# A change to a kernel

A Trainium2 kernel in raw Bass. Each change is traced through the code before it is run; then its result is given, and at the end why.

## The inputs

From the reference program:

~~~python
kernel_name = 'mk_decoder_postln_d1_seqx_r8_e7f242'
~~~

The reference program's inputs, by name, type and shape:

~~~text
x: float32 [32, 128, 128]
ctx_1024: float32 [32, 77, 128]
L0_attn_Wq: float32 [128, 128]
L0_attn_bq: float32 [128]
L0_attn_Wk: float32 [128, 128]
L0_attn_bk: float32 [128]
L0_attn_Wv: float32 [128, 128]
L0_attn_bv: float32 [128]
L0_attn_Wo: float32 [128, 128]
L0_attn_bo: float32 [128]
L0_xattn_W_Q: float32 [16, 128, 64]
L0_xattn_W_K: float32 [16, 128, 64]
L0_xattn_W_V: float32 [16, 128, 64]
L0_xattn_W_O: float32 [1024, 128]
L0_ffn_Wr: float32 [128, 8]
L0_ffn_W1: float32 [8, 128, 512]
L0_ffn_b1: float32 [8, 512]
L0_ffn_W2: float32 [8, 512, 128]
L0_ffn_b2: float32 [8, 128]
~~~

## The kernel

This version passes the check below. Parts that the changes do not touch are left out, as marked.

~~~python
from collections import namedtuple
from contextlib import ExitStack
import concourse.bass as bass
from concourse import mybir
ALU = mybir.AluOpType
ACT = mybir.ActivationFunctionType
AX = mybir.AxisListType
F32 = mybir.dt.float32
F32R = mybir.dt.float32r
BF16 = mybir.dt.bfloat16
I32 = mybir.dt.int32
P = 128
B = 32
PAIRS = B // 2
KEYS = 77
HEADS = 16
DK = 64
HK = HEADS * KEYS
CH = -(-HK // P)
HKP = CH * P
E = 8
F = 512
FC = F // P
EPS = 1e-5
SELF_SCALE = -1.0 / 8.0
CROSS_SCALE = 1.0 / 8.0
ROW = P + E
RING_BANKS = 4
PHASES = 4
KEYS_MAIN = 64
KEYS_REST = KEYS - KEYS_MAIN
REST = 8 * KEYS_REST
GROUPS = [(0, 4), (4, 8), (8, CH)]
def early_heads(phase):
    return range(0, 8) if phase % 2 == 0 else range(8, 16)
def units_of(phase):
    units = [(("P2T", 1, g), "post") for g in range(3)]
    units += [("QK", "prep"), ("V", "prep"), (("AV2", 1), "post")]
    if phase == 0:
        units += [(("rest first", u), "first pair") for u in range(4)] + [(("VO first", u), "first pair") for u in range(4)]
    units += [(("VO", u), "values") for u in range(2)]
    if phase == 3:
        units += [(("A", h), "A first") for h in range(8)]
    heads = [(("A", h), "A even" if phase % 2 == 0 else "A odd") for h in early_heads(phase)]
    units += heads[0:3] + [(("P2T", 0, g), "cross") for g in range(3)] + [("x2T", "post")]
    units += heads[3:6] + [(("AV2", 0), "cross")]
    if phase in (1, 2):
        units += [(("rest", u), "rest 1" if phase == 1 else "rest 2") for u in range(2 * phase - 2, 2 * phase)]
    units += heads[6:8] + [(("VO", u), "values") for u in range(2, 4)] + [("LG", "post")]
    while len(units) % RING_BANKS:
        units.append((("none", len(units)), None))
    return units
def runs(stage, q):
    if stage == "prep":
        return -1 <= q < PAIRS - 1
    if stage == "cross":
        return 0 <= q < PAIRS
    if stage == "post":
        return 1 <= q <= PAIRS
    if stage == "ahead":
        return q % 2 == 0 and -2 <= q < PAIRS - 2
    if stage == "main keys":
        return -2 <= q < PAIRS - 2
    if stage == "A first":
        return q == -1
    if stage == "A even":
        return q % 2 == 0 and 0 <= q < PAIRS - 2
    if stage == "A odd":
        return q % 2 == 1 and -1 <= q < PAIRS - 2
    if stage == "values":
        return 0 <= q < PAIRS - 1
    if stage == "first pair":
        return q == 0
    if stage == "rest 1":
        return q % PHASES == 1 and 1 <= q < PAIRS - 4
    if stage == "rest 2":
        return q % PHASES == 2 and 2 <= q < PAIRS - 4
    return False
UNITS = [units_of(phase) for phase in range(PHASES)]
SLOT = [{name: k for k, (name, _) in enumerate(units)} for units in UNITS]
A_SLOT = (0, 1, 0, 2)
At = namedtuple("At", "p first nth turn")
TOKENS = B * P
TOPK = max(4, -(-2 * TOKENS // E))
SB = TOPK // P
NONE = float(TOKENS)
VALUES_BY_DVE = (1,)
FIRST_HEADS_BY_DVE = (1, 3, 5, 7)
LAST_BY_POOL = (1, 3, 5)
WARM = 12
ROUNDS = 15
FOUR = 0x40800000
NBIT = 21
def answer_shift(r):
    return 2 * (ROUNDS - 1 - r) - NBIT
LEFTS = sum(answer_shift(r) > 0 for r in range(ROUNDS))
def shifted_four(r):
    k = answer_shift(r)
    v = FOUR << k & 0xFFFFFFFF if k >= 0 else FOUR >> -k
    return v - (1 << 32) if v >> 31 else v
def clip(n, most):
    return max(0, min(n, most)) if isinstance(n, int) else n
def bank_of(at, name):
    return SLOT[at.first % PHASES][name] % RING_BANKS
def step_before(at):
    return At(at.p - 1, at.first - 1, None, at.turn)
def fills_before(at, name):
    bank = bank_of(at, name)
    phase = at.first % PHASES
    total = sum(runs(stage, q) for q in range(-2, at.first) for k, (_, stage) in enumerate(UNITS[q % PHASES])
                if k % RING_BANKS == bank)
    total += sum(runs(stage, at.first) for k, (_, stage) in enumerate(UNITS[phase][:SLOT[phase][name]])
                 if k % RING_BANKS == bank)
    if at.turn is not None:
        each = sum(runs(stage, q) for q in range(1, 1 + PHASES) for k, (_, stage) in enumerate(UNITS[q % PHASES])
                   if k % RING_BANKS == bank)
        total = each * at.turn + total
    return total
def by_act(c):
    return 2 if c == B // 4 - 1 else 4 - (c % 2 == 0)
def wait(eng, sem, count):
    if isinstance(count, int) and count <= 0:
        return
    eng.wait_ge(sem, count)
def wait_apart(eng, sem, count, passed):
    wait(eng, sem, count)
    if not isinstance(count, int):
        eng.sem_inc(passed, 1)
def attention_steps(eng, step):
    def at(p, first, nth, turn=None):
        step(At(p, first, nth, turn))
    for p in range(-2, 1):
        at(p, p, (p + 1) // 2)
    with eng.Fori(0, (PAIRS - 4) // PHASES) as i:
        for k in range(1, 1 + PHASES):
            at(PHASES * i + k, k, 2 * i + (k + 1) // 2, i)
    for p in range(PAIRS - 3, PAIRS + 1):
        at(p, p, (p + 1) // 2)
def decoder_layer(nc, x, ctx_1024, ctx_rest, WqWkWo, Wv, bqkv, bo, W_Q, W_K, W_V, W_O, Wr, W1, b1, W2, b2, out):
    ctx = ExitStack()
    with ctx:
        def sb(name, shape, dt=F32):
            return ctx.enter_context(nc.sbuf_tensor(name, shape, dt))
        def sem(name):
            return ctx.enter_context(nc.semaphore(name))
        PS = ctx.enter_context(nc.psum_tensor("PS", [P, 8, 512], F32))
        ring = [PS[:, 3 + k, :] for k in range(RING_BANKS)]
        small = PS[:, 7, :]
        ident = sb("ident", [P, P])
        ones = sb("ones", [P, P])
        mhalf = sb("mhalf", [P, 2])
        wv = sb("wv", [P, P])
        brow = sb("brow", [1, P + E * P])
        bcol = sb("bcol", [P, 3])
        bq = sb("bq", [P, 1])
        shared1 = sb("shared1", [P, 3 * SB * ROW])
        xg = shared1[:, :].rearrange("p (b s n) -> p b s n", b=3, s=SB)
        won = sb("won", [P, HEADS // 2, P])
        wT = sb("wT", [P, 3, P])
        wvo = sb("wvo", [P, 2, P])
        wheadsT = sb("wheadsT", [P, 3, HEADS // 2, P])
        with ExitStack() as attention:
            def part(name, shape, dt=F32):
                return attention.enter_context(nc.sbuf_tensor(name, shape, dt))
            halves = [part(f"heads_{k}", [P, 2 * HEADS, P], F32R) for k in ("hi", "lo")]
            cT = [part(f"cT_{k}", [P, 4 * KEYS], F32R) for k in ("hi", "lo")]
            cmain = [part(f"cmain_{k}", [P, 2, 2 * KEYS_MAIN], F32R) for k in ("hi", "lo")]
            VOeven = part("VOeven", [P, 2 * HKP])
        MT = [t[:, 0:HEADS, :] for t in halves]
        NN = [t[:, HEADS:2 * HEADS, :] for t in halves]
        fin = sb("fin", [P, B, P])
        w1 = sb("w1", [P, E, F])
        w2 = sb("w2", [P, E, FC, P])
        wr = sb("wr", [P, E])
        b1T = sb("b1T", [P, E * FC])
        b2b = sb("b2b", [P, E, P])
        xboth = [sb(f"xboth{k}", [P, 2, 2, P]) for k in range(2)]
        xin = [t[:, 0, :, :] for t in xboth]
        xT = [t[:, 1, :, :] for t in xboth]
        cin = sb("cin", [P, 4 * KEYS])
        crin = sb("crin", [P, REST])
        crest = [sb(f"crest_{k}", [P, REST], F32R) for k in ("hi", "lo")]
        stage = sb("stage", [REST, 2, 4 * P])
        xbo = sb("xbo", [P, 2, P])
        qT = sb("qT", [P, 2, P])
        kT = sb("kT", [P, 2, P])
        vs = sb("vs", [P, 2, P])
        smin = sb("smin", [P, 2])
        pself = sb("pself", [P, 2, P])
# ... lines 190 to 207 left out
        pn = sb("pn", [P, 2, HKP])
        ye = pn[:, :, :].rearrange("p e n -> p (e n)")[:, 0:2 * TOPK].rearrange("p (b s d) -> p b s d", b=2, s=SB)
        pT = sb("pT", [P, 2, HKP])
        xeT = pT[:, 0, 0:TOPK]
        first_rest = pT[0:REST, 1, 0:8 * P].rearrange("p (u n) -> p u n", u=2)
# ... lines 213 to 235 left out
        three = sb("three", [P, 4], I32)
        shifts = sb("shifts", [P, ROUNDS], I32)
        pattern = sb("pattern", [P, ROUNDS + 1, 4], I32)
# ... lines 239 to 241 left out
        before = sb("before", [P, P], BF16)
# ... lines 243 to 273 left out
        consts = sem("consts")
# ... lines 275 to 329 left out
        thrb_full = sem("thrb_full")
        taken_done = sem("taken_done")
        prefix_full = sem("prefix_full")
        onehot_done = sem("onehot_done")
        tokens_done = sem("tokens_done")
        list_full = sem("list_full")
        idx_done = sem("idx_done")
        gathered = [[sem(f"gathered{b}_{h}") for h in range(SB)] for b in range(3)]
        xeT_full = sem("xeT_full")
        xeT_done = sem("xeT_done")
        hid_full = sem("hid_full")
        hid_done = sem("hid_done")
        ye_full = sem("ye_full")
        ye_added = sem("ye_added")
        ye_done = sem("ye_done")
        cleared = sem("cleared")
        scattered = [sem(f"scattered{k}") for k in range(2)]
        fin_x = sem("fin_x")
        landed_in = [sem(f"landed_in{c}") for c in range(B // 4)]
        landed_added = sem("landed_added")
        last_by_pool = sem("last_by_pool")
        fin_var = sem("fin_var")
        fin_rstd = sem("fin_rstd")
        fin_shifted = sem("fin_shifted")
        fin_done = sem("fin_done")
        fin_pool = sem("fin_pool")
        fin_dve = sem("fin_dve")
        out_done = sem("out_done")
        table = nc.dram_tensor("table", [TOKENS, ROW], F32, kind="Internal").ap()
        spread = [nc.dram_tensor(f"spread{e}", [TOKENS, P], F32, kind="Internal").ap() for e in range(E)]
        rest = nc.dram_tensor("rest", [PAIRS // PHASES, 2 * PHASES, HEADS, KEYS_REST, P], F32, kind="Internal").ap()
        rest_pairs = rest.rearrange("r (q e) (c h) k d -> (r q) (h k) e c d", e=2, c=2)
        to_clear = [t.rearrange("(q p e) d -> q p (e d)", q=PAIRS, p=P) for t in spread]
        def ring_wait_free(eng, at, name):
            wait(eng, free[bank_of(at, name)], fills_before(at, name))
        def ring_wait_full(eng, at, name):
            wait(eng, full[bank_of(at, name)], fills_before(at, name) + 1)
        def ring_wait_copied(eng, at, name):
            wait(eng, free[bank_of(at, name)], fills_before(at, name) + 1)
        HID_BANKS = (5, 6)
        CONSTS = 21
        SETUP = [("M", g) for g in range(4)] + [("fold", 0)] + [("N", g) for g in range(4)]
        SETUP_BANK = [0, 1, 2, 0, 1, 2, 0, 1, 2]
        FOLD = SETUP.index(("fold", 0))
        N_FIRST = FOLD + 1
        def setup_wait_copied(eng, k):
            if k in DVE_UNITS:
                eng.wait_ge(setup_dve, DVE_UNITS.index(k) + 1)
            else:
                eng.wait_ge(setup_act, ACT_UNITS.index(k) + 1)
        def setup_copy(k, copy):
            kind, g = SETUP[k]
            src = PS[:, SETUP_BANK[k], :]
            if kind == "fold":
                copy(wvo[:, :, :].rearrange("p a b -> p (a b)"), src[:, 0:2 * P], 1.0)
            else:
                hi, lo = [t.rearrange("p (b i a) d -> p b a i d", a=2, i=4)[:, g // 2, g % 2, :, :]
                          for t in (MT if kind == "M" else NN)]
                copy((hi, lo), src.rearrange("p (i d) -> p i d", d=P), CROSS_SCALE if kind == "M" else 1.0)
        ACT_UNITS = list(range(len(SETUP)))
        DVE_UNITS = [k for k, (kind, _) in enumerate(SETUP) if kind in "MN"]
        def values_pair(at):
            return (at.first + 1) % 2
        def heads_by_dve(at, h):
            return at.first == -1 and h % 8 in FIRST_HEADS_BY_DVE
        def head_copy(at, h, copy):
            name = ("A", h)
            odd = A_SLOT[(at.first // 2 * 2 + 3) % PHASES]
            if at.first % 2:
                odd = A_SLOT[(at.first + 2) % PHASES]
            src = ring[bank_of(at, name)][:, 0:4 * KEYS].rearrange("p (q e k) -> p q e k", q=2, e=2)
            dst = A.rearrange("p (s e) n -> p s e n", e=2)[:, 0:3:odd, :, h * KEYS:(h + 1) * KEYS]
            if odd == 1:
                dst = A.rearrange("p (s e) n -> p s e n", e=2)[:, 0:2, :, h * KEYS:(h + 1) * KEYS]
            copy(name, dst, src)
        def halves_of(at, name, copy):
            kind, u = name
            to = VO[0 if kind == "VO first" else values_pair(at)]
            src = ring[bank_of(at, name)]
            rows = slice(KEYS_MAIN * (u // 2), KEYS_MAIN * (u // 2 + 1))
            for e in range(2):
                copy(name, src[KEYS_MAIN * e:KEYS_MAIN * (e + 1), :],
                     to[rows, e, 4 * (u % 2):4 * (u % 2) + 4, :].rearrange("p c d -> p (c d)"), e == 1)
# ... lines 413 to 417 left out
        def _(sp):
# ... lines 419 to 447 left out
            def store_first_rest(at, first, last):
                for u in range(4):
                    ring_wait_copied(sp, at, ("rest first", u))
                for b in range(first, last):
                    for half, rows in enumerate((stage, first_rest)):
                        sp.dma_start(rest[0][b, 8 * half:8 * half + 8, :, :].rearrange("h k d -> k h d"),
                                     rows[KEYS_REST * b:KEYS_REST * (b + 1), :, :].rearrange("k u (h d) -> k (u h) d", d=P)
# ... lines 455 to 492 left out
                    store_rest(at, 1)
            sp.wait_ge(consts, 18)
            attention_steps(sp, step)
            sp.dma_start(w1[:, :, :], W1).then_inc(w1_in, 16)
            sp.dma_start(w2[:, :, :, :], W2).then_inc(w2_in, 16)
            for k in range(2):
                sp.wait_ge(stored[k], 16 * PAIRS // 2)
            sp.wait_ge(gates_done, 2)
            by_token = table.rearrange("(t b) d -> t b d", t=P)
            sp.dma_start(by_token[:, :, P:ROW], gates[:, :, :]).then_inc(gates_stored, 16)
            sp.dma_start(fin[:, :, :], by_token[:, :, 0:P]).then_inc(fin_x, 16)
            for e in range(E):
                sp.wait_ge(scattered[e % 2], 16 * SB * (e // 2 + 1))
                rows = spread[e].rearrange("(t b) d -> t b d", t=P)
                for c in range(B // 4):
                    if e:
                        sp.wait_ge(landed_added, B // 4 * (e - 1) + c + 1)
                    sp.dma_start(landed[:, 4 * c:4 * c + 4, :], rows[:, 4 * c:4 * c + 4, :]).then_inc(landed_in[c], 16)
            for c in range(B // 4):
                sp.wait_ge(fin_done, sum(by_act(k) for k in range(c + 1)))
                sp.wait_ge(fin_pool, c // 2 + 1)
                if c == B // 4 - 1:
                    sp.wait_ge(fin_dve, 1)
                sp.dma_start(out[:, 4 * c:4 * c + 4, :],
                             fin[:, 4 * c:4 * c + 4, :]).then_inc(out_done, 16)
            sp.wait_ge(gates_stored, 16)
            sp.wait_ge(out_done, 16 * (B // 4))
        def blocks_through(e, n):
            return 2 * e + 1 + (n if e == E - 1 else n // 4)
        def y_bank(e, h, s):
            if e == E - 1:
                return PS[:, (1, 2, 3, 4)[s], h * P:(h + 1) * P]
            return PS[:, 1 + h, s * P:(s + 1) * P]
        @block.gpsimd
        def _(pool):
            pool.memset(ident[:, :], 0.0).then_inc(consts, 1)
            pool.memset(ones[:, :], 1.0).then_inc(consts, 1)
            pool.wait_ge(consts, 1)
            pool.affine_select(out=ident[:, :], in_=ident[:, :], compare_op=ALU.not_equal, fill=1.0,
                               base=0, pattern=[[-1, P]], channel_multiplier=1).then_inc(consts, 1)
            pool.memset(mhalf[:, :], -0.5).then_inc(consts, 1)
            pool.iota(iota[:, :], [[1, P]], base=0, channel_multiplier=0).then_inc(consts, 1)
            pool.iota(iotab[:, :], [[1, B]], base=0, channel_multiplier=0).then_inc(consts, 1)
            pool.iota(iotap[:, :], [[1, 1]], base=0, channel_multiplier=B).then_inc(consts, 1)
            pool.memset(three[:, 3:4], 0).then_inc(consts, 1)
            pool.iota(three[:, 0:3], [[1, 3]], base=1, channel_multiplier=0).then_inc(consts, 1)
            pool.iota(shifts[:, 0:LEFTS], [[-2, LEFTS]], base=answer_shift(0), channel_multiplier=0).then_inc(consts, 1)
            pool.iota(shifts[:, LEFTS:ROUNDS], [[2, ROUNDS - LEFTS]], base=-answer_shift(LEFTS),
                      channel_multiplier=0).then_inc(consts, 1)
            pool.memset(count[:, :, 3:7], float(TOPK)).then_inc(consts, 1)
            pool.iota(groupi[:, :], [[1, P]], base=0, channel_multiplier=E - 1).then_inc(consts, 1)
            pool.memset(beforef[:, :], 0.0).then_inc(consts, 1)
            pool.memset(keep[:, :, :], 1.0).then_inc(consts, 1)
            pool.memset(zeros[:, :], 0.0).then_inc(consts, 1)
            pool.memset(onesb[:, :], 1.0).then_inc(consts, 1)
            pool.wait_ge(consts, 17)
            pool.memset(keep[:, :, 0:1], 0.0).then_inc(consts, 1)
            pool.affine_select(out=beforef[:, :], in_=beforef[:, :], compare_op=ALU.is_gt, fill=-1.0, base=0,
                               pattern=[[1, P]], channel_multiplier=-1).then_inc(consts, 1)
            pool.tensor_copy(pcol[:, :], iotap[:, :]).then_inc(consts, 1)
            pool.wait_ge(consts, CONSTS - 1)
            pool.tensor_copy(before[:, :], beforef[:, :]).then_inc(consts, 1)
            def step(at):
                p, first, nth, turn = at
                parity = first % 2
                prep, cross = runs("prep", first), runs("cross", first)
                if first == -1:
                    setup_wait_copied(pool, FOLD)
                if prep:
                    wait(pool, x_in[1 - parity], 16 * (nth + 1))
                    for e in range(2):
                        i = pool.tensor_tensor(xbo[:, e, :], xin[1 - parity][:, e, :], wvo[:, 1, :], ALU.add)
                    i.then_inc(xbo_done, 1)
                def main_keys():
                    if parity == 0:
                        wait_apart(pool, ct_lo, nth + 2, passed_pool)
                    if first == 0:
                        ring_wait_full(pool, at, ("VO first", 3))
                    for k in range(2):
                        i = pool.tensor_copy(
                            cmain[k][:, parity, :].rearrange("p (e k) -> p e k", e=2),
                            cT[k][:, :].rearrange("p (b k) -> p b k", b=4)[:, 2 * parity:2 * parity + 2, 0:KEYS_MAIN])
                    i.then_inc(cmain_done, 1)
                def divided(e):
                    wait(pool, crcp_done, 2 * p + e + 1)
                    for at_pn, a, b in ((0, 0, KEYS_MAIN), (HEADS * KEYS_MAIN, KEYS_MAIN, KEYS)):
                        i = pool.tensor_tensor(
                            pn[:, e, at_pn:at_pn + HEADS * (b - a)].rearrange("p (h k) -> p h k", h=HEADS),
                            pc[:, e, :].rearrange("p (h k) -> p h k", h=HEADS)[:, :, a:b],
                            crcp[:, e, :].unsqueeze(2).to_broadcast([P, HEADS, b - a]), ALU.mult)
                    i.then_inc(pn_done, 1)
                def second_power(q, e):
                    wait(pool, var2, 2 * q + e + 1)
                    pool.tensor_tensor(rs2[:, e:e + 1], ve2[:, e:e + 1], mhalf[:, 0:1], ALU.pow).then_inc(rstd2, 1)
                if cross:
                    divided(0)
# ... lines 589 to 638 left out
            add_last(LAST_BY_POOL[0])
            for c in range(B // 4):
                if c and c - 1 in LAST_BY_POOL[:-1]:
                    add_last(LAST_BY_POOL[LAST_BY_POOL.index(c - 1) + 1])
                pool.wait_ge(fin_var, c + 1)
                pool.tensor_tensor(rsf[:, 4 * c:4 * c + 4], vef[:, 4 * c:4 * c + 4],
                                   mhalf[:, 0:1].to_broadcast([P, 4]), ALU.pow).then_inc(fin_rstd, 1)
                if c % 2 == 0:
                    fin_last_batch(c)
        @block.scalar
        def _(act):
            act.dma_start(brow[:, 0:P], bo.rearrange("(a n) -> a n", a=1)).then_inc(small_in, 16)
            act.dma_start(bcol[:, :], bqkv).then_inc(small_in, 16)
            act.dma_start(wr[:, :], Wr).then_inc(route_in, 16)
            act.dma_start(b1T[:, :], b1).then_inc(route_in, 16)
            act.dma_start(brow[:, P:P + E * P], b2.rearrange("(a e) d -> a (e d)", a=1)).then_inc(route_in, 16)
            def set_up(dst, src, scale):
                if isinstance(dst, tuple):
                    dst = dst[0]
                act.activation(dst, src, ACT.Copy, scale=scale).then_inc(setup_act, 1)
            def set_up_units(first, last):
                for k in ACT_UNITS:
                    if first <= k < last:
                        act.wait_ge(setup_full, k + 1)
                        setup_copy(k, set_up)
            def copy(at, name, dst, src):
                ring_wait_full(act, at, name)
                act.activation(dst, src, ACT.Copy).then_inc(free[bank_of(at, name)], 1)
            def step(at):
                p, first, nth, turn = at
                parity, phase = first % 2, first % PHASES
                def bank(name):
                    return ring[bank_of(at, name)]
                def cross_exp(e):
                    wait(act, s2_free, 2 * p + e + 1)
                    act.activation(pc[:, e, :], pc[:, e, :], ACT.Exp).then_inc(cexp_done, 1)
                def cross_pT(e):
                    for g, (a, b) in enumerate(GROUPS):
                        name = ("P2T", e, g)
                        rows = REST if a == 8 else P
                        copy(at, name, pT[0:rows, e, a * P:b * P], bank(name)[0:rows, 0:(b - a) * P])
                def logits_copy():
                    copy(at, "LG", logits[:, bass.ds(2 * (p - 1), 2), :].rearrange("p e n -> p (e n)"),
                         bank("LG")[:, 0:2 * E])
                def copy_half(name, src, dst, last):
                    if not last:
                        ring_wait_full(act, at, name)
                    i = act.activation(dst, src, ACT.Copy)
                    if last:
                        i.then_inc(free[bank_of(at, name)], 1)
                def values_copy(u):
                    if u not in VALUES_BY_DVE:
                        halves_of(at, ("VO", u), copy_half)
                def heads_copy(which):
                    for h in which:
                        if not heads_by_dve(at, h):
                            head_copy(at, h, lambda name, dst, src: copy(at, name, dst, src))
                def x1_transposed():
                    wait(act, self_full, 4 * (p + 1) + 4)
                    act.activation(x1T[:, :, :].rearrange("p e t -> p (e t)"), small[:, 0:2 * P],
                                   ACT.Copy).then_inc(self_free, 1)
                mine = early_heads(phase)
                def self_exp():
                    wait(act, smin_done, p + 2)
                    for e in range(2):
                        act.activation(pself[:, e, :], small[:, e * P:(e + 1) * P], ACT.Exp, bias=smin[:, e:e + 1],
                                       scale=-1.0, accum_out=ssum[:, e:e + 1]).then_inc(sexp_done, 1)
                def self_pT():
                    wait(act, self_full, 4 * (p + 1) + 2)
                    act.activation(pselfT[:, :, :].rearrange("p e t -> p (e t)"), small[:, 0:2 * P],
                                   ACT.Copy).then_inc(self_free, 1)
                def rest_copy(name):
                    copy(at, name, rest_half(name), bank(name)[0:REST, :])
                def queries_copy():
                    ring_wait_full(act, at, "QK")
                    if first == -1:
                        act.wait_ge(bq_done, 1)
                    act.activation(qT[:, :, :].rearrange("p e t -> p (e t)"), bank("QK")[:, 0:2 * P], ACT.Identity,
                                   bias=bq[:, 0:1], scale=SELF_SCALE)
                    act.activation(kT[:, :, :].rearrange("p e t -> p (e t)"), bank("QK")[:, 2 * P:4 * P], ACT.Identity,
                                   bias=bcol[:, 1:2]).then_inc(free[bank_of(at, "QK")], 1)
                def own_values_copy():
                    copy(at, "V", vs[:, :, :].rearrange("p e t -> p (e t)"), bank("V")[:, 0:2 * P])
# ... lines 722 to 773 left out
                if post:
                    copy(at, "x2T", x2T[:, :, :].rearrange("p e t -> p (e t)"), bank("x2T")[:, 0:2 * P])
# ... lines 776 to 826 left out
        def _(dve):
            dve.wait_ge(consts, 9)
            for r in range(ROUNDS + 1):
                shift = max(2 * (ROUNDS - 1 - r), 0)
                if r == 0:
                    i = dve.tensor_scalar(pattern[:, r, :], three[:, :], shift, None, ALU.logical_shift_left)
                elif r < ROUNDS:
                    i = dve.tensor_scalar(pattern[:, r, :], three[:, :], shift, shifted_four(r - 1),
                                          ALU.logical_shift_left, ALU.bitwise_xor)
                else:
                    i = dve.tensor_scalar(pattern[:, r, :], three[:, :], 0, shifted_four(r - 1),
                                          ALU.bitwise_and, ALU.bitwise_xor)
            i.then_inc(chain, 1)
            dve.wait_ge(consts, 13)
# ... lines 841 to 871 left out
            def step(at):
# ... lines 873 to 929 left out
                def copy(name, dst, src):
                    ring_wait_full(dve, at, name)
                    dve.tensor_copy(dst, src).then_inc(free[bank_of(at, name)], 1)
                def heads_copy(heads):
                    for h in heads:
                        if heads_by_dve(at, h):
                            head_copy(at, h, copy)
# ... lines 937 to 972 left out
                if first == 0:
                    for u in (1, 3):
                        name = ("rest first", u)
                        copy(name, rest_half(name), ring[bank_of(at, name)][0:REST, :])
# ... lines 977 to 1021 left out
            for r in range(ROUNDS):
                now = pattern[:, 0, :] if r == 0 else cand[:, r % 2, :]
# ... lines 1024 to 1027 left out
                dve.tensor_tensor(nextpat[:, :], pattern[:, r + 1, :], now[:, 3:4].to_broadcast([P, 4]),
# ... lines 1029 to 1038 left out
            dve.tensor_scalar(thr8[:, :], ident[0:E, 0:E], cand[0:E, ROUNDS % 2, 3:4].bitcast(F32), None,
# ... lines 1040 to 1131 left out
                if e >= 2:
                    add_landed(e - 2, B // 8, B // 4)
            add_landed(E - 3, 0, B // 4)
            last_results()
            add_landed(E - 2, 0, B // 4)
            def fin_shift(c):
                dve.wait_ge(fin_rstd, c + 1)
                dve.scalar_tensor_tensor(out=nmf[:, 4 * c:4 * c + 4],
                                         in0=mvf[:, 4 * c:4 * c + 4, 0:1].rearrange("p b a -> p (b a)"), scalar=-1.0,
                                         in1=rsf[:, 4 * c:4 * c + 4], op0=ALU.mult, op1=ALU.mult).then_inc(fin_shifted, 1)
            dve.wait_ge(landed_added, B // 4 * (E - 1))
            for c in range(B // 4):
                if c in LAST_BY_POOL:
                    dve.wait_ge(last_by_pool, LAST_BY_POOL.index(c) + 1)
                else:
                    dve.wait_ge(landed_in[c], 16 * E)
                    link(dve.tensor_tensor(fin[:, 4 * c:4 * c + 4, :], fin[:, 4 * c:4 * c + 4, :],
                                           landed[:, 4 * c:4 * c + 4, :], ALU.add))
                for b in range(4 * c, 4 * c + 4):
                    i = dve.bn_stats(stf[:, b, :], fin[:, b, :])
                link(i)
                for b in range(4 * c, 4 * c + 4):
                    i = dve.bn_aggr(mvf[:, b, :], stf[:, b, :])
                link(i)
                dve.tensor_scalar(vef[:, 4 * c:4 * c + 4], mvf[:, 4 * c:4 * c + 4, 1:2].rearrange("p b a -> p (b a)"), EPS,
                                  None, ALU.add).then_inc(fin_var, 1)
                if c:
                    fin_shift(c - 1)
            fin_shift(B // 4 - 1)
            for b in (B - 2, B - 1):
                i = dve.tensor_scalar(fin[:, b, :], fin[:, b, :], mvf[:, b, 0:1], rsf[:, b:b + 1],
                                      ALU.subtract, ALU.mult)
            i.then_inc(fin_dve, 1)
        @block.tensor
        def _(pe):
            pe.wait_ge(consts, 2)
            def keep_warm(n, bank=7):
                for _ in range(n):
                    pe.matmul(PS[:, bank, 0:P], ones[:, :], ones[:, :], start=True, stop=True)
            keep_warm(WARM)
            pe.wait_ge(consts, 4)
            def set_up_unit(k):
                kind, g = SETUP[k]
                for earlier in range(k - 1, -1, -1):
                    if SETUP_BANK[earlier] == SETUP_BANK[k]:
                        setup_wait_copied(pe, earlier)
                        break
                bank = PS[:, SETUP_BANK[k], :]
                if kind == "fold":
                    pe.wait_ge(small_in, 16 * 2)
                    pe.wait_ge(wv_in, 16)
                    pe.matmul(bank[:, 0:P], wv[:, :], wT[:, 2, :], start=True, stop=True)
                    pe.matmul(bank[:, P:2 * P], bcol[:, 2:3].to_broadcast([P, P]), wT[:, 2, :], start=True, stop=False)
                    i = pe.matmul(bank[:, P:2 * P], ones[0:1, :], brow[0:1, 0:P], start=False, stop=True)
                else:
                    if g == 0:
                        for w in ((0, 1) if kind == "M" else (2,)):
                            pe.wait_ge(heads_in[w], 16)
                        if kind == "N":
                            pe.wait_ge(wo_in, 16)
                    lo = DK * (g % 2)
                    for j in range(4):
                        c = 4 * (g // 2) + j
                        lhsT = wheadsT[lo:lo + DK, 1 if kind == "M" else 2, c, :]
                        rhs = wheadsT[lo:lo + DK, 0, c, :] if kind == "M" else won[lo:lo + DK, c, :]
                        i = pe.matmul(bank[:, j * P:(j + 1) * P], lhsT, rhs, start=True, stop=True)
                i.then_inc(setup_full, 1)
            def step(at):
                p, first, nth, turn = at
                parity, phase = first % 2, first % PHASES
                def unit(name):
                    ring_wait_free(pe, at, name)
                    return ring[bank_of(at, name)]
                def done(i, name):
                    i.then_inc(full[bank_of(at, name)], 1)
                def products(bank, pairs):
                    for n, (a, b) in enumerate(pairs):
                        i = pe.matmul(bank, a, b, start=(n == 0), stop=(n == len(pairs) - 1))
                    return i
                def heads(which):
                    hi, lo = [t[:, :] for t in cT]
                    for h in which:
                        name = ("A", h)
                        done(products(unit(name)[:, 0:4 * KEYS],
                                      ((MT[0][:, h, :], hi), (MT[0][:, h, :], lo), (MT[1][:, h, :], hi))), name)
                def values(name):
                    kind, u = name
                    hi, lo = [t[:, 0 if kind == "VO first" else values_pair(at), :] for t in cmain]
                    h = 8 * (u % 2) + u // 2
                    n_hi, n_lo = [t[:, h:h + 7:2, :] for t in NN]
                    done(products(unit(name), ((hi, n_hi), (lo, n_hi), (hi, n_lo))), name)
                def rest_values(name):
                    kind, u = name
                    hi, lo = [t[:, :] for t in crest]
                    n_hi, n_lo = [t[:, 4 * u:4 * u + 4, :].rearrange("p h d -> p (h d)") for t in NN]
                    done(products(unit(name)[0:REST, :], ((hi, n_hi), (lo, n_hi), (hi, n_lo))), name)
                def cross_scores(e):
                    wait(pe, s2_free, 2 * p + e)
                    for n in range(3):
                        a, b = n * 512, min((n + 1) * 512, HK)
                        i = pe.matmul(PS[:, n, 0:b - a], x1T[:, e, :], A[:, 2 * A_SLOT[phase] + e, a:b], start=True, stop=True)
                    i.then_inc(s2_full, 1)
                def cross_pT(q, e):
                    wait(pe, pn_done, 2 * q + e + 1)
                    for g, (a, b) in enumerate(GROUPS):
                        name = ("P2T", e, g)
                        bank = unit(name)
                        for c in range(a, b):
                            n, rows = (c * P, P) if c < 8 else (8 * P + (c - 8) * REST, REST)
                            i = pe.transpose(bank[0:rows, (c - a) * P:(c - a + 1) * P], pn[:, e, n:n + rows], ident[:, :])
                        done(i, name)
                def cross_out(e, par):
                    name = ("AV2", e)
                    bank = unit(name)
                    ring_wait_copied(pe, at, ("P2T", e, 2))
                    if e == 0:
                        wait(pe, rest_in[parity], 32 * (nth + 1 - parity))
                    for c in range(CH):
                        rows = P if c < 8 else REST
                        i = pe.matmul(bank[:, 0:P], pT[0:rows, e, c * P:(c + 1) * P], VO[par][0:rows, e, c, :],
                                      start=(c == 0), stop=(c == CH - 1))
                    done(i, name)
                def router():
                    bank = unit("LG")
                    ring_wait_copied(pe, at, "x2T")
                    for e in range(2):
                        i = pe.matmul(bank[:, e * E:(e + 1) * E], x2T[:, e, :], wr[:, :], start=True, stop=True)
                    done(i, "LG")
                def self_scores():
                    wait(pe, self_free, 3 * (p + 1))
                    ring_wait_copied(pe, at, "QK")
                    for e in range(2):
                        i = pe.matmul(small[:, e * P:(e + 1) * P], qT[:, e, :], kT[:, e, :], start=True, stop=True)
                    i.then_inc(self_full, 1)
                def self_transposes():
                    wait(pe, sexp_done, 2 * (p + 1) + 2)
                    for e in range(2):
                        i = pe.transpose(small[:, e * P:(e + 1) * P], pself[:, e, :], ident[:, :])
                    i.then_inc(self_full, 1)
                def self_values():
                    wait(pe, self_free, 3 * (p + 1) + 1)
                    for e in range(2):
                        i = pe.matmul(small[:, e * P:(e + 1) * P], pselfT[:, e, :], vs[:, e, :], start=True, stop=True)
                    i.then_inc(self_full, 1)
                def project_queries():
                    bank = unit("QK")
                    if first == -1:
                        pe.wait_ge(self_in, 16)
                    wait(pe, x_in[1 - parity], 16 * (nth + 1))
                    for j in range(2):
                        i = pe.matmul(bank[:, j * 2 * P:(j + 1) * 2 * P], wT[:, j, :],
                                      xT[1 - parity].rearrange("p e t -> p (e t)"), start=True, stop=True)
                    done(i, "QK")
                def project_values():
                    bank = unit("V")
                    for e in range(2):
                        i = pe.matmul(bank[:, e * P:(e + 1) * P], xT[1 - parity][:, e, :], wvo[:, 0, :], start=True, stop=True)
                    done(i, "V")
                def x1_transposes():
                    wait(pe, x1_done, 2 * (p + 1) + 2)
                    for e in range(2):
                        i = pe.transpose(small[:, e * P:(e + 1) * P], x1[1 - parity][:, e, :], ident[:, :])
                    i.then_inc(self_full, 1)
                if first == -1:
                    project_queries()
                    for k in range(N_FIRST):
                        set_up_unit(k)
                    self_scores()
                    setup_wait_copied(pe, FOLD)
                    project_values()
                    pe.wait_ge(ct_lo, 1)
                    setup_wait_copied(pe, 0)
                    setup_wait_copied(pe, 1)
                    heads(range(0, 4))
                    self_transposes()
                    heads(range(4, 8))
                    self_values()
                    for k in range(N_FIRST, N_FIRST + 3):
                        set_up_unit(k)
                    setup_wait_copied(pe, 2)
                    setup_wait_copied(pe, 3)
                    heads(range(8, 12))
                    set_up_unit(N_FIRST + 3)
                    heads(range(12, 16))
                    x1_transposes()
                    pe.wait_ge(route_in, 16 * 3)
                    for k in range(N_FIRST, len(SETUP)):
                        setup_wait_copied(pe, k)
                    return
                prep, cross, post = runs("prep", first), runs("cross", first), runs("post", first)
                alone = first == PAIRS - 1
                ahead = runs("A even", first) or runs("A odd", first)
                mine = early_heads(phase)
                if cross:
                    wait(pe, self_free, 3 * p + 3)
                    if parity == 0:
                        for h in range(12, 16):
                            ring_wait_copied(pe, step_before(at), ("A", h))
                    cross_scores(0)
                if post:
                    keep_warm(10 if first == PAIRS else 0)
                    cross_pT(p - 1, 1)
                if prep:
                    project_queries()
                    project_values()
# ... lines 1337 to 1352 left out
                if cross and first:
                    keep_warm(14 if alone else 0)
# ... lines 1355 to 1361 left out
                if cross:
                    keep_warm(6 if alone else 0)
                    cross_pT(p, 0)
                if post:
                    wait(pe, x2_done, 2 * (p - 1) + 2)
                    bank = unit("x2T")
                    for e in range(2):
                        i = pe.transpose(bank[:, e * P:(e + 1) * P], x2[1 - parity][:, e, :], ident[:, :])
# ... lines 1370 to 1374 left out
                if cross:
                    keep_warm(10 if alone else 0)
# ... lines 1377 to 1399 left out
            pe.wait_ge(consts, CONSTS)
            pe.wait_ge(gates_done, 2)
            for g in range(2):
                i = pe.transpose(PS[:, 0, g * P:(g + 1) * P],
                                 gates[:, B // 2 * g:B // 2 * (g + 1), :].rearrange("p b e -> p (b e)"), ident[:, :])
# ... lines 1405 to 1432 left out
            def transpose_rows(e, h):
                if e:
                    pe.wait_ge(xeT_done, 2 * (e - 1) + h + 1)
                for s in range(4):
                    pe.wait_ge(gathered[e % 3][4 * h + s], 16 * (e // 3 + 1))
                    i = pe.transpose(PS[:, 3 + h, s * P:(s + 1) * P], xg[:, e % 3, 4 * h + s, 0:P], ident[:, :])
# ... lines 1439 to 1534 left out
~~~

## The check

Each version is built for the chip and then run in the instruction-level simulator with its race detector on. The run must end, and the outputs must be finite and agree with the reference within bounds. A version can fail by a data race, a semaphore race, a deadlock, NaN or inf, wrong values, a read of memory that it has not written, or a refusal by the build. The simulator fills memory that was never written with NaN and refuses most reads of bytes that still belong to an earlier tile.

## Change 1, to the kernel above

~~~diff
--- before.py
+++ after.py
@@ -9,6 +9,7 @@
 F32R = mybir.dt.float32r
 BF16 = mybir.dt.bfloat16
 I32 = mybir.dt.int32
+U16 = mybir.dt.uint16
 P = 128
 B = 32
 PAIRS = B // 2
@@ -147,6 +148,7 @@
         ring = [PS[:, 3 + k, :] for k in range(RING_BANKS)]
         small = PS[:, 7, :]
         ident = sb("ident", [P, P])
+        identb = sb("identb", [P, P], BF16)
         ones = sb("ones", [P, P])
         mhalf = sb("mhalf", [P, 2])
         wv = sb("wv", [P, P])
@@ -367,7 +369,7 @@
         def ring_wait_copied(eng, at, name):
             wait(eng, free[bank_of(at, name)], fills_before(at, name) + 1)
         HID_BANKS = (5, 6)
-        CONSTS = 21
+        CONSTS = 23
         SETUP = [("M", g) for g in range(4)] + [("fold", 0)] + [("N", g) for g in range(4)]
         SETUP_BANK = [0, 1, 2, 0, 1, 2, 0, 1, 2]
         FOLD = SETUP.index(("fold", 0))
@@ -530,6 +532,10 @@
             pool.wait_ge(consts, 1)
             pool.affine_select(out=ident[:, :], in_=ident[:, :], compare_op=ALU.not_equal, fill=1.0,
                                base=0, pattern=[[-1, P]], channel_multiplier=1).then_inc(consts, 1)
+            pool.memset(identb[:, :], 0.0).then_inc(consts, 1)
+            pool.wait_ge(consts, 4)
+            pool.affine_select(out=identb[:, :], in_=identb[:, :], compare_op=ALU.not_equal, fill=1.0,
+                               base=0, pattern=[[-1, P]], channel_multiplier=1).then_inc(consts, 1)
             pool.memset(mhalf[:, :], -0.5).then_inc(consts, 1)
             pool.iota(iota[:, :], [[1, P]], base=0, channel_multiplier=0).then_inc(consts, 1)
             pool.iota(iotab[:, :], [[1, B]], base=0, channel_multiplier=0).then_inc(consts, 1)
@@ -545,7 +551,7 @@
             pool.memset(keep[:, :, :], 1.0).then_inc(consts, 1)
             pool.memset(zeros[:, :], 0.0).then_inc(consts, 1)
             pool.memset(onesb[:, :], 1.0).then_inc(consts, 1)
-            pool.wait_ge(consts, 17)
+            pool.wait_ge(consts, 19)
             pool.memset(keep[:, :, 0:1], 0.0).then_inc(consts, 1)
             pool.affine_select(out=beforef[:, :], in_=beforef[:, :], compare_op=ALU.is_gt, fill=-1.0, base=0,
                                pattern=[[1, P]], channel_multiplier=-1).then_inc(consts, 1)
@@ -676,7 +682,8 @@
                     for g, (a, b) in enumerate(GROUPS):
                         name = ("P2T", e, g)
                         rows = REST if a == 8 else P
-                        copy(at, name, pT[0:rows, e, a * P:b * P], bank(name)[0:rows, 0:(b - a) * P])
+                        copy(at, name, pT[0:rows, e, a * P:b * P].bitcast(U16).rearrange("p (c q j) -> p c q j", q=P, j=2),
+                             bank(name)[0:rows, 0:(b - a) * P].bitcast(U16).rearrange("p (c j q) -> p c q j", q=P, j=2))
                 def logits_copy():
                     copy(at, "LG", logits[:, bass.ds(2 * (p - 1), 2), :].rearrange("p e n -> p (e n)"),
                          bank("LG")[:, 0:2 * E])
@@ -1169,7 +1176,7 @@
                 for _ in range(n):
                     pe.matmul(PS[:, bank, 0:P], ones[:, :], ones[:, :], start=True, stop=True)
             keep_warm(WARM)
-            pe.wait_ge(consts, 4)
+            pe.wait_ge(consts, 5)
             def set_up_unit(k):
                 kind, g = SETUP[k]
                 for earlier in range(k - 1, -1, -1):
@@ -1238,7 +1245,11 @@
                         bank = unit(name)
                         for c in range(a, b):
                             n, rows = (c * P, P) if c < 8 else (8 * P + (c - 8) * REST, REST)
-                            i = pe.transpose(bank[0:rows, (c - a) * P:(c - a + 1) * P], pn[:, e, n:n + rows], ident[:, :])
+                            halves = pn[:, e, n:n + rows].bitcast(BF16)
+                            for j in range(2):
+                                at_j = 2 * (c - a) + j
+                                i = pe.transpose(bank.bitcast(BF16)[0:rows, at_j * P:(at_j + 1) * P], halves[:, j::2],
+                                                 identb[:, :])
                         done(i, name)
                 def cross_out(e, par):
                     name = ("AV2", e)
~~~

### Trace

1. The hunks, in order:
   - `U16` is a new dtype name.
   - `identb` is a new SBUF tensor, [128,128] BF16, 256 bytes per partition.
   - `CONSTS` goes from 21 to 23.
   - Pool gets three new instructions: a memset of `identb` with an increment of `consts`, `pool.wait_ge(consts, 4)`, and an affine_select on `identb` with an increment.
   - Pool's `wait_ge(consts, 17)` becomes 19.
   - ScalarE's `cross_pT` copies ring banks to `pT` as U16, with a permutation.
   - TensorE's `wait_ge(consts, 4)` becomes 5.
   - TensorE's `cross_pT` does two BF16 transposes per chunk with `identb`.

2. The shape of the new transposes.
   - `pn[:, e, n:n + rows].bitcast(BF16)` is [128, 2·rows], and `halves[:, j::2]` is [128, rows].
   - The output is [rows, 128] at bf16 columns `at_j * P`.
   - In group (0,4), c=0 gives at_j 0 and 1, and c=3 gives 6 and 7, so the last column is 1023. That is 1024 × 2 = 2048 bytes, exactly one bank.
   - With HK=1232, CH=10. In group (8,10), rows=104, n is 1024 then 1128, and at_j runs 0 to 3, which is 1024 bytes.
   - Everything stays inside the bank.

3. Is a bf16 transpose legal and right in PSUM? The Trainium skill's PSUM page says transposes write the input dtype uncast, and that 1- or 2-byte transposes write pairs as 4-byte words. They are right where the step is one, the runs are even and the start is on a 4-byte boundary. Here each run is 128 elements and starts at a multiple of 256 bytes, so every pair is an aligned word. The clearing of `has_written` bits does no harm, since nothing accumulates in a P2T unit.

4. Can the low halves of a float32, read as bf16, be NaN patterns that spread? They can hold exponent 255. A transpose moves data rather than summing it if `transpose_mode` passes bits; the Trainium skill does not say how a NaN payload fares. This stays an open risk, later in time than the set-up.

5. The copy back.
   - The source `p (c j q) -> p c q j` takes half j of token q in chunk c, and the destination `p (c q j)` puts it at 2q+j. Low half j=0 lands first, which matches the order in which `halves[:, 0::2]` took it.
   - ScalarE computes in fp32, and a uint16 value up to 65535 is exact there, so the bits come back whole.
   - PSUM may be read by ScalarE at any dtype aligned to its element, and the narrow write goes to SBUF. For c=8, 9 the rows are 104 on both sides. The arithmetic of the copy holds.

6. Synchronisation of ring banks: each unit still ends with one `done(i, name)`, on its last transpose. Matmuls complete in program order on TensorE, so that increment covers all eight. The copy still increments `free` once, so `fills_before` counts are unchanged.

7. Now the numbering of `consts` on Pool. Before the change:
   - ident memset 1, ones 2, ident select 3, mhalf 4
   - iota 5, iotab 6, iotap 7
   - `three[:, 3:4]` memset 8, `three[:, 0:3]` iota 9
   - shifts 10 and 11, count 12, groupi 13, beforef 14, keep 15, zeros 16, onesb 17
   - keep column 18, beforef select 19, pcol 20, before 21

   After the change:
   - ident memset 1, ones 2, ident select 3, identb memset 4, identb select 5, mhalf 6
   - iota 7, iotab 8, iotap 9
   - `three` memset 10, `three` iota 11
   - shifts 12 and 13, count 14, groupi 15, beforef 16, keep 17, zeros 18, onesb 19
   - keep column 20, beforef select 21, pcol 22, before 23

8. The waits, against the new numbers.
   - Pool's `wait_ge(consts, 4)` comes after the four increments of ident memset, ones, ident select and identb memset, so it covers the memset that the select reads.
   - Pool's 19 covers keep (17) and beforef (16).
   - `CONSTS - 1` is 22, which covers the beforef select that `before` reads.
   - TensorE's first wait of 2 still means ident memset and ones. Its 5 covers `ident` and `identb`.
   - TensorE's `wait_ge(consts, CONSTS)` becomes 23, all increments.

9. SyncE's `sp.wait_ge(consts, 18)` is not in the diff. Before, 18 covered the keep column; now it covers up to zeros. If its steps read only `zeros`, this is enough. The lines that use it are left out, so nothing rests on it.

10. VectorE's first line is `dve.wait_ge(consts, 9)`, also not in the diff. What does it guard? Next comes `dve.tensor_scalar(pattern[:, r, :], three[:, :], shift, None, ALU.logical_shift_left)`, which reads all four columns of `three`. Before, 9 was exactly the iota that fills `three[:, 0:3]`, the last writer. Now 9 is reached by iotap, with the memset of `three[:, 3:4]` (10) and the iota of `three[:, 0:3]` (11) still to come.

11. Does another edge order those writes before the read? The wait is the first instruction in VectorE's block, so nothing earlier on that engine can have waited for Pool. The waits added by the change are on Pool and TensorE only. Pool does not wait for VectorE in this stretch, so there is no order the other way either. On release at 9, Pool goes on to the two writes while VectorE reads the same bytes. This suspicion does not close.

12. The second VectorE wait, `dve.wait_ge(consts, 13)`, is stale in the same way: it used to cover groupi and count, and now ends at the second shifts iota. Its readers are left out, so only the risk is noted.

13. Weighing. The certain fault is the read of `three` on VectorE with no order against Pool's two writes, at the very start and on every schedule. The same read may also see bytes not yet written, so a report of unwritten memory, or wrong thresholds later, is the rival description. The missing order is the root and is what a race detector names. The NaN question of step 4 is met much later. The forecast is a data race on `three`.

Verdict before the run: it fails with a data race (chance of passing: 4 in 100).

### Result

The version failed with a data race.

~~~text
RaceCondition: Single-core race (core 0)
READ(three) without proper synchronization with prior op WRITE(three) which is Pool instruction #15, but this READ is only synchronized with Pool instructions through #14.
Prior Instruction I-676 :  PL Memset out=[dt.int32@three_set+3:[[4, 128], [1, 1]]] mode=Const constant=0  update:S[consts]++1
Current Instruction I-2318 : DVE TensorScalarPtr wait:S[consts]>=9 out=[dt.int32@pattern_set:[[64, 128], [1, 4]]] in=[dt.int32@three_set:[[4, 128], [1, 4]], 28] op0=AluOpType.logical_shift_left reverse0=False op1=AluOpType.bypass reverse1=False apply_transpose=False is_tensor_scalar_addr=False is_scalar_tensor_tensor=False is_tensor_tensor_scan=False negate_second_output=False 
~~~

## Trying a fix

Step 10 found it. The message's `wait:S[consts]>=9` reaches only Pool #14, while the memset of `three+3` is #15. The early `identb` increments shifted every later count. Moving them last restores 9, 13 and 18 together, and likely any literal counts in left-out lines.

~~~diff
--- before.py
+++ after.py
@@ -533,8 +533,4 @@
             pool.affine_select(out=ident[:, :], in_=ident[:, :], compare_op=ALU.not_equal, fill=1.0,
                                base=0, pattern=[[-1, P]], channel_multiplier=1).then_inc(consts, 1)
-            pool.memset(identb[:, :], 0.0).then_inc(consts, 1)
-            pool.wait_ge(consts, 4)
-            pool.affine_select(out=identb[:, :], in_=identb[:, :], compare_op=ALU.not_equal, fill=1.0,
-                               base=0, pattern=[[-1, P]], channel_multiplier=1).then_inc(consts, 1)
             pool.memset(mhalf[:, :], -0.5).then_inc(consts, 1)
             pool.iota(iota[:, :], [[1, P]], base=0, channel_multiplier=0).then_inc(consts, 1)
@@ -552,11 +548,15 @@
             pool.memset(zeros[:, :], 0.0).then_inc(consts, 1)
             pool.memset(onesb[:, :], 1.0).then_inc(consts, 1)
-            pool.wait_ge(consts, 19)
+            pool.wait_ge(consts, 17)
             pool.memset(keep[:, :, 0:1], 0.0).then_inc(consts, 1)
             pool.affine_select(out=beforef[:, :], in_=beforef[:, :], compare_op=ALU.is_gt, fill=-1.0, base=0,
                                pattern=[[1, P]], channel_multiplier=-1).then_inc(consts, 1)
             pool.tensor_copy(pcol[:, :], iotap[:, :]).then_inc(consts, 1)
+            pool.wait_ge(consts, CONSTS - 3)
+            pool.tensor_copy(before[:, :], beforef[:, :]).then_inc(consts, 1)
+            pool.memset(identb[:, :], 0.0).then_inc(consts, 1)
             pool.wait_ge(consts, CONSTS - 1)
-            pool.tensor_copy(before[:, :], beforef[:, :]).then_inc(consts, 1)
+            pool.affine_select(out=identb[:, :], in_=identb[:, :], compare_op=ALU.not_equal, fill=1.0,
+                               base=0, pattern=[[-1, P]], channel_multiplier=1).then_inc(consts, 1)
             def step(at):
                 p, first, nth, turn = at
@@ -1177,5 +1177,5 @@
                     pe.matmul(PS[:, bank, 0:P], ones[:, :], ones[:, :], start=True, stop=True)
             keep_warm(WARM)
-            pe.wait_ge(consts, 5)
+            pe.wait_ge(consts, CONSTS)
             def set_up_unit(k):
                 kind, g = SETUP[k]
~~~

The `three` iota is increment 9 again and `before` is 21; the `identb` memset and select become 22 and 23. `CONSTS - 3` covers 20, `CONSTS - 1` covers the memset, and TensorE waits for all 23 before any transpose. Pool's printed constant stretch waits only on `consts`, so no cycle arises. The remaining risk is a second fault hidden so far: the handling of NaN bit patterns in the BF16 transposes, or the U16 copy. Chance of passing: 80 in 100.

The patched version passed the check.

The run confirms that the race is gone and that the outputs, bf16 transposes included, agree in the simulator; the patched version was not run on a chip. The patch cures the fault and keeps the change. It adds more order than needed: TensorE's set-up now waits for all 23, though `identb` is first read in `cross_pT`. Literal counts in left-out lines were a guess, and no hunk was tested alone.

## Why change 1 failed

The rule, from the code and the message: a count threshold vouches only for the instructions whose increments it counts and for what is ordered before them. Before the change, VectorE's wait was safe because the last writer of `three` was exactly the increment it counted to.

A chip could be harmed: the Trainium skill's architecture page says engines are unsynchronised except through semaphores, so VectorE may read `three` before Pool writes it and build wrong `pattern` values (not run).

The trace in hindsight. Steps 7, 10 and 11 decided it, and their numbers recount correctly. One slip: step 6 says "that increment covers all eight"; units (0,4) and (4,8) have eight transposes, but group (8,10) has four. Its conclusion stands, because the increment sits on the last.

The first result settles step 13's doubt: the check reported a race, not a read of unwritten memory. Step 4's risk did no harm in the simulator on the check's inputs, since the patched version passed with the bf16 transposes in place; that says nothing of NaN payloads on a chip.

Step 12's stale `dve.wait_ge(consts, 13)` was real in the count, but its readers are left out, as are those of step 9's `consts` 18. In the patched version groupi is the thirteenth again and the keep column the eighteenth.

To carry over. When a change adds increments to a counting semaphore in the middle of a sequence, recount every wait on that semaphore on every engine, including those the diff does not touch, and raise each threshold that no longer covers the instruction it guards. Adding the increments at the end leaves the earlier counts as they were; only the waits that need the new instructions must then be raised.
